# A change to a kernel

A Trainium2 kernel in raw Bass. Each change is traced through the code before it is run; then its result is given, and at the end why.

## The inputs

From the reference program:

~~~python
kernel_name = 'mk_prb_d4_jaxref_r8_4db829'
~~~

The reference program's inputs, by name, type and shape:

~~~text
L0_attn_x: float32 [4, 512, 256]
L0_attn_Wq: float32 [256, 256]
L0_attn_bq: float32 [256]
L0_attn_Wk: float32 [256, 256]
L0_attn_bk: float32 [256]
L0_attn_Wv: float32 [256, 256]
L0_attn_bv: float32 [256]
L0_attn_Wo: float32 [256, 256]
L0_attn_bo: float32 [256]
L0_ffn_w_gate_up: float32 [2048, 256]
L0_ffn_w_proj: float32 [256, 1024]
L1_attn_Wq: float32 [256, 256]
L1_attn_Wk: float32 [256, 256]
L1_attn_Wv: float32 [256, 256]
L1_attn_Wo: float32 [256, 256]
L1_attn_conv_w: float32 [256, 4]
L1_attn_conv_b: float32 [256]
L1_attn_Wig: float32 [256, 256]
L1_attn_b_ig: float32 [256]
L1_attn_Wog: float32 [256, 256]
L1_attn_b_og: float32 [256]
L1_attn_Wg: float32 [16, 256]
L1_attn_b_g: float32 [16]
L1_attn_gn_w: float32 [256]
L1_attn_gn_b: float32 [256]
L1_attn_mn_w: float32 [256]
L1_attn_mn_b: float32 [256]
L1_ffn_input_ids: int32 [4, 128]
L1_ffn_gate_w: float32 [16, 256]
L1_ffn_gate_b: float32 [16]
L1_ffn_W1: float32 [16, 176, 256]
L1_ffn_W3: float32 [16, 176, 256]
L1_ffn_W2: float32 [16, 256, 176]
L1_ffn_Ws1: float32 [176, 256]
L1_ffn_Ws3: float32 [176, 256]
L1_ffn_Ws2: float32 [256, 176]
L2_attn_wq: float32 [256, 256]
L2_attn_wk: float32 [256, 256]
L2_attn_wv: float32 [256, 256]
L2_attn_wo: float32 [256, 256]
L2_ffn_gate_cp: float32 [2033]
L2_ffn_up_cp: float32 [2033]
L2_ffn_down_cp: float32 [2033]
L3_attn_Wq: float32 [256, 256]
L3_attn_bq: float32 [256]
L3_attn_Wk: float32 [256, 256]
L3_attn_bk: float32 [256]
L3_attn_Wv: float32 [256, 256]
L3_attn_bv: float32 [256]
L3_attn_Wo: float32 [256, 256]
L3_attn_bo: float32 [256]
L3_ffn_router_w: float32 [8, 256]
L3_ffn_shared_gate: float32 [176, 256]
L3_ffn_shared_up: float32 [176, 256]
L3_ffn_shared_down: float32 [256, 176]
L3_ffn_w_gate: float32 [8, 176, 256]
L3_ffn_w_up: float32 [8, 176, 256]
L3_ffn_w_down: float32 [8, 256, 176]
~~~

## The kernel

This version passes the check below. Parts that the changes do not touch are left out, as marked.

~~~python
from contextlib import ExitStack
import numpy as np
import concourse.bass as bass
from concourse import mybir
from concourse.alu_op_type import AluOpType as ALU
ACT = mybir.ActivationFunctionType
AX = mybir.AxisListType
F32 = mybir.dt.float32
F32R = mybir.dt.float32r
BF16 = mybir.dt.bfloat16
I32 = mybir.dt.int32
U32 = mybir.dt.uint32
P = 128
BATCH, T, C = 4, 512, 256
KC = C // P
TT = T // P
NT = BATCH * TT
H, D = 16, 16
G = H // 4
STEPS = BATCH * G
STACK = 64
# ... lines 22 to 26 left out
HID = 4 * C
J = HID // P
I = 176
E1, CAP = 16, 128
SLOTS = E1 * CAP
E3 = 8
CH = E3 + E3 // 2
NEG = -1e30
class Count:
    def __init__(self, nc, ctx, name, by=1):
        self.sem, self.by, self.n, self.base = ctx.enter_context(nc.semaphore(name)), by, 0, 0
    def up(self):
        self.n += self.by
        return self.sem, self.by
    def now(self):
        return self.sem, self.n
    def at(self, events):
        return self.sem, self.base + events * self.by
class Banks:
# ... lines 46 to 52 left out
        at = {}
# ... lines 54 to 62 left out
    def tile(self, key):
        return self.psum[:, self.place[key][0], :]
# ... lines 65 to 67 left out
    def free(self, key):
        bank, turn = self.place[key]
        return self.emptied[bank], turn
    def fill(self, key):
        return self.filled[self.place[key][0]], 1
    def full(self, key):
        bank, turn = self.place[key]
        return self.filled[bank], turn
    def drain(self, key):
        return self.emptied[self.place[key][0]], 1
    def done(self, key):
        bank, turn = self.place[key]
# ... lines 80 to 85 stand in the diff
        out.append(item)
        if n % every == every - 1:
            out, side = out + side[:each], side[each:]
    return out + side
def carry_out(order, parts):
    for item in order:
        part = parts.get(item[0])
        if part is not None:
            part(*item[1:])
class Place:
    pass
# ... lines 97 to 101 left out
def turned(pe, out, blocks, ident):
    last = None
    for n, block in enumerate(blocks):
        last = pe.transpose(out[:, n * P:(n + 1) * P], block, ident)
    return last
class Kernel:
    def __init__(self, nc, ctx, d):
        self.nc, self.ctx, self.d = nc, ctx, d
# ... lines 110 to 117 stand in the diff
    def begin(self, order, rings):
        for c in self.counts.values():
            c.base = c.n
        self.banks.seat_all(order, rings)
EVENTS = ("dve_step", "act_step", "pool_step",
          "variance", "rstd", "normed", "high_cut", "low_cut", "gate_made", "tanh", "squared", "summed", "inverse_rms", "residual_added",
          "raw_made", "stacked", "k_extra_in", "rows_made", "weighed",
          "w16", "magnitude", "sign", "restored", "ternary_made",
# ... lines 126 to 132 stand in the diff
    out = w_out[:, :, :].rearrange("p (a b) c -> p a (b c)", b=2)
    return jobs + [(d["ffn0_out"][:, k, :], out[:, k, :]) for k in range(4)]
# ... lines 135 to 137 left out
def ternary_sync(k, st, jobs):
    sp, c = k.nc.sync, k.counts
    def ternary(n):
        if n >= DEPTH:
            sp.wait_ge(*c["w16"].at(n - DEPTH + 1))
        sp.dma_start(st.raw[n % DEPTH][:, :], jobs[n][0]).then_inc(*st.raw_in[n % DEPTH].up())
    carry_out(ternary_order(jobs), {"ternary": ternary})
def ternary_scalar(k, st, jobs):
    act, c = k.nc.scalar, k.counts
    def ternary(n):
# ... lines 148 to 151 left out
        act.copy(t.w16[:, :], st.raw[n % DEPTH][:, :]).then_inc(*c["w16"].up())
# ... lines 153 to 157 left out
    pe, c, banks = k.nc.tensor, k.counts, k.banks
    pe.wait_ge(*k.loads["constants_cast"].now())
    def ternary(n):
        key = ("ternary", n)
# ... lines 162 to 166 left out
    dve, c, banks = k.nc.vector, k.counts, k.banks
    def ternary(n):
        key, t = ("ternary", n), st.tern[n % DEPTH]
# ... lines 170 to 172 left out
        dve.scalar_tensor_tensor(t.mask[:, :], t.scale[:, :], 257.0 / 512, t.mag[:, :], ALU.mult, ALU.is_lt).then_inc(*c["dve_step"].up())
        dve.wait_ge(*c["dve_step"].now())
        dve.tensor_tensor(t.what[:, :], t.mask[:, :], t.scale[:, :], ALU.mult).then_inc(*c["dve_step"].up())
        dve.wait_ge(*c["dve_step"].now())
        dve.tensor_tensor(t.diff[:, :], t.what[:, :], t.mag[:, :], ALU.subtract).then_inc(*c["dve_step"].up())
# ... lines 178 to 191 left out
        sb = lambda *a: k.sb(ctx, *a)
        st = Place()
        ident, st.groups = sb("ident_loaded", [P, P]), sb("groups", [P, P], BF16)
        st.raw = [sb(f"tern_raw{i}", [P, 512]) for i in range(DEPTH)]
        st.raw_in = [k.load(f"tern_raw_in{i}") for i in range(DEPTH)]
        st.tern = []
# ... lines 198 to 209 left out
        nc.vector.tensor_copy(k.ident_r[:, :], ident[:, :]).then_inc(*c["dve_step"].up())
# ... lines 211 to 225 left out
def load_weights(k, n):
    loaded, at = k.load(f"weights{n}"), 0
    for name in weight_names(k.d, n):
        _, kc, m = k.d[name].shape
        k.w[name] = k.places[n % 2][:, at:at + kc * m].rearrange("p (k m) -> p k m", k=kc)
        at += kc * m
        k.nc.sync.dma_start(k.w[name], k.d[name]).then_inc(*loaded.up())
def stream_buffers(k, ctx):
    k.streams += 1
    sb = lambda name, *a: k.sb(ctx, f"{name}_{k.streams}", *a)
    st = Place()
    st.stats, st.moments, st.rstd = sb("stats", [P, TT, 6]), sb("moments", [P, TT, 2]), sb("rstd", [P, TT])
    st.xn, st.xnT, st.rowsT = sb("xn", [P, TT, C]), sb("xnT", [P, KC, T]), sb("rowsT", [P, KC, T])
    return st
def vector_stats(k, st, b):
    dve, c = k.nc.vector, k.counts
    for tt in range(TT):
        dve.bn_stats(st.stats[:, tt, :], k.x[:, b * TT + tt, :]).then_inc(*c["dve_step"].up())
    for tt in range(TT):
        dve.wait_ge(*c["dve_step"].now())
        dve.bn_aggr(st.moments[:, tt, :], st.stats[:, tt, :]).then_inc(*c["dve_step"].up())
    dve.wait_ge(*c["dve_step"].now())
    if b > 0:
        dve.wait_ge(*c["rstd"].at(b))
    dve.tensor_scalar(st.rstd[:, :], st.moments[:, :, 1], EPS, None, ALU.add).then_inc(*c["variance"].up())
def gpsimd_rstd(k, st, b):
    pool, c = k.nc.gpsimd, k.counts
    pool.wait_ge(*c["variance"].at(b + 1))
    pool.tensor_tensor(st.rstd[:, :], st.rstd[:, :], k.minus_half[:, 0:TT], ALU.pow).then_inc(*c["rstd"].up())
# ... lines 255 to 257 left out
    for tt in range(TT):
# ... lines 259 to 261 left out
    pe, banks = k.nc.tensor, k.banks
    turned(pe, banks.tile(key), [rows[:, tt, kc * P:(kc + 1) * P] for tt in range(TT)], k.ident).then_inc(*banks.fill(key))
def vector_add(k, x_turn, b, tt, key, psum, scale=None):
    dve, banks = k.nc.vector, k.banks
    xt = k.x[:, b * TT + tt, :]
    dve.wait_ge(*banks.full(key))
    if (b, tt) in x_turn:
# ... lines 269 to 273 left out
    x_turn[b, tt] = banks.done(key)
def attention_buffers(k, ctx, block):
    nc, c = k.nc, k.counts
    sb = lambda name, *a: k.sb(ctx, f"{name}_{block}", *a)
    st = Place()
    st.stats, st.moments, st.rstd = sb("stats", [P, TT, 6]), sb("moments", [P, TT, 2]), sb("rstd", [P, TT])
    st.xn, st.xnT, st.rowsT = sb("xn", [P, TT, C]), [sb(f"xnT{i}", [P, KC, T]) for i in range(2)], sb("rowsT", [P, KC, T])
    st.raw = sb("raw", [P, 2 * G, TT, 4 * D])
    st.stack = [sb(f"stack{i}", [P, 2 * K_ROWS + 3 * D]) for i in range(2)]
    st.qsT, st.ksT = ([sb(f"{n}sT{i}", [P, 2, T], F32R) for i in range(3)] for n in "qk")
    st.v = [sb(f"v{i}", [P, TT, H, 32]) for i in range(2)]
    st.max, st.inv_sum = sb("max", [P, 2, TT, 4]), sb("inv_sum", [P, H])
    st.probs = [sb(f"probs{i}", [P, 2, T]) for i in range(4)]
    st.acc_sb, st.heads_out = sb("acc_sb", [P, T]), sb("heads_out", [P, KC, TT, P])
    for engine, step, t, v in ((nc.vector, c["dve_step"], st.stack[0], st.v[0]), (nc.gpsimd, c["pool_step"], st.stack[1], st.v[1])):
# ... lines 289 to 314 left out
        at = (b + 1) * G
# ... lines 316 to 322 left out
    pe, c, banks = k.nc.tensor, k.counts, k.banks
    def turn_xn(b):
        key = ("turn_xn", b)
        pe.wait_ge(*banks.free(key))
        pe.wait_ge(*c["normed"].at((b + 1) * TT))
        for kc in range(KC):
# ... lines 329 to 331 left out
        key = ("proj", b, tt)
        pe.wait_ge(*banks.free(key))
        pe.wait_ge(*banks.done(("turn_xn", b)))
        tokens = [st.xnT[b % 2][:, kc, tt * P:(tt + 1) * P] for kc in range(KC)]
# ... lines 336 to 353 left out
        key = ("max", s, hp, qt)
# ... lines 355 to 367 left out
        key, q0 = ("score", s, kt, hp), kt * P if causal else 0
# ... lines 369 to 381 left out
        key, b, g, q0 = ("sum", s), s // G, s % G, kt * P if causal else 0
# ... lines 383 to 394 left out
        key = ("heads", s)
# ... lines 396 to 399 left out
        key = ("turn_heads", b)
        pe.wait_ge(*banks.free(key))
        pe.wait_ge(*banks.done(("heads", (b + 1) * G - 1)))
        for kc in range(KC):
# ... lines 404 to 406 left out
        key = ("out", b)
        pe.wait_ge(*banks.free(key))
        pe.wait_ge(*banks.done(("turn_heads", b)))
        for tt in range(TT):
# ... lines 411 to 415 left out
    act, c, banks = k.nc.scalar, k.counts, k.banks
    def turn_q(s):
        key = ("turn_q", s)
# ... lines 419 to 423 left out
        key = ("turn_k", s)
# ... lines 425 to 429 left out
        key = ("turn_max", s)
# ... lines 431 to 433 left out
        key, n, q0 = ("score", s, kt, hp), pair_no(s, kt, hp), kt * P if causal else 0
# ... lines 435 to 439 left out
        key = ("sum", s)
# ... lines 441 to 445 left out
        key = ("turn_heads", b)
# ... lines 447 to 452 left out
    dve, c, banks = k.nc.vector, k.counts, k.banks
# ... lines 454 to 460 left out
        key = ("proj", b, tt)
# ... lines 462 to 473 left out
        rows, b, g = st.stack[s % 2], s // G, s % G
        raw = st.raw[:, :, :, :].rearrange("p (s g) t e -> p s g (t e)", s=2)[:, :, g, :].rearrange("p s (n d) -> p s n d", d=D)
# ... lines 476 to 479 left out
        dve.tensor_copy(stacked(rows, 0, 0).bitcast(F32R), raw).then_inc(*c["dve_step"].up())
        dve.wait_ge(*c["dve_step"].now())
        dve.tensor_copy(stacked(rows, 2 * D, D).bitcast(F32R), raw).then_inc(*c["dve_step"].up())
        dve.tensor_tensor(stacked(rows, D, 2 * D).bitcast(F32R), raw, stacked(rows, 0, 0), ALU.subtract).then_inc(*c["stacked"].up())
    def max_(s, hp, qt):
        key, n = ("max", s, hp, qt), (qt + 1) * P
        top = st.max[:, s % 2, qt, 2 * hp:2 * hp + 2]
# ... lines 487 to 497 left out
        top = st.max[:, s % 2, :, :].rearrange("p t h -> p (t h)")
# ... lines 499 to 504 left out
        dve.tensor_scalar(cols[:, :, AUG + 2].bitcast(F32R), top, -1.0, None, ALU.mult).then_inc(*c["dve_step"].up())
# ... lines 506 to 508 left out
        key, b, g = ("heads", s), s // G, s % G
# ... lines 510 to 521 left out
        key, xt = ("out", b), k.x[:, b * TT:(b + 1) * TT, :]
# ... lines 523 to 527 left out
    pool, c, banks = k.nc.gpsimd, k.counts, k.banks
# ... lines 529 to 537 left out
    dve.tensor_scalar(bias[:, 0, :], bias[:, 0, :], 0.25, None, ALU.mult).then_inc(*c["dve_step"].up())
    dve.wait_ge(*loaded.now())
    dve.tensor_scalar(wqk[:, :, 0:C], wqk[:, :, 0:C], 0.25, None, ALU.mult).then_inc(*c["dve_step"].up())
# ... lines 541 to 544 left out
        at = b * G
# ... lines 546 to 557 left out
    sp, load, inbox = k.nc.sync, k.load("load0"), k.load("inbox_zeroed")
# ... lines 559 to 566 left out
    pe, c, banks = k.nc.tensor, k.counts, k.banks
# ... lines 568 to 573 left out
    def up(b, j):
        half(("up", b, j), b, HID + j * P)
    def mean_square(b):
        key = ("mean_square", b)
        pe.wait_ge(*banks.free(key))
        pe.wait_ge(*c["summed"].at((b + 1) * J))
        for tt in range(TT):
# ... lines 581 to 583 left out
        key = ("down", b, tt)
# ... lines 585 to 591 left out
    act, c, banks = k.nc.scalar, k.counts, k.banks
    act.wait_ge(*k.loads["inbox_zeroed"].now())
    def turn_xn(b):
        key = ("turn_xn", b)
# ... lines 596 to 601 left out
        key, n = ("gate", b, j), b * J + j
# ... lines 603 to 617 left out
    dve, c, banks = k.nc.vector, k.counts, k.banks
# ... lines 619 to 627 left out
    def up(b, j):
        key, h = ("up", b, j), st.h[(b * J + j) % 2][:, :]
        dve.wait_ge(*banks.full(key))
        dve.wait_ge(*banks.done(("gate", b, j)))
        dve.tensor_tensor(h, banks.tile(key), h, ALU.mult).then_inc(*banks.drain(key))
# ... lines 633 to 718 left out
    def up(b, j):
        half(("up", b, j), b, I + j * P, shared_rows(j))
# ... lines 721 to 728 left out
ROUTE = ("logits", "route_exp", "route_log", "route_score", "route_top", "route_weight", "count", "send")
# ... lines 730 to 1082 left out
    def up(b, j):
        key, h = ("up", b, j), st.hT[0:shared_rows(j), j, :]
        dve.wait_ge(*banks.full(key))
        dve.wait_ge(*banks.done(("gate", b, j)))
        dve.tensor_tensor(h, banks.tile(key)[0:shared_rows(j), :], h, ALU.mult).then_inc(*banks.drain(key))
# ... lines 1088 to 1093 left out
def block1_gpsimd(k, st, order, sent):
    pool, c, banks = k.nc.gpsimd, k.counts, k.banks
    def kv(b):
# ... lines 1097 to 1101 left out
        pool.tensor_tensor(st.inflow[:, :, :], st.qk[:, :, C:2 * C], st.v1[:, :, :], ALU.mult).then_inc(*c["kv"].up())
# ... lines 1103 to 1106 left out
    def send(b):
        pool.wait_ge(*c["slots_made"].at(b + 1))
        for tt in range(TT):
            for n in range(2):
# ... lines 1111 to 1117 stand in the diff
    for step in range(E1 + 3):
        out += [(stages[n], step - n) for n in (3, 2, 1, 0) if 0 <= step - n < E1]
# ... lines 1120 to 1146 stand in the diff
    def turn_hidden(e):
        key, h = ("turn_hidden", e), st.hidden[e % EXPERT_TURN]
        pe.wait_ge(*banks.free(key))
        pe.wait_ge(*banks.done(("unit", e)))
        pe.transpose(banks.tile(key)[:, 0:P], h[:, 0:P], k.ident)
        pe.transpose(banks.tile(key)[0:I - P, P:2 * P], h[:, P:I], k.ident).then_inc(*banks.fill(key))
    def expert_out(e):
        key, hT = ("expert_out", e), st.hT[e % EXPERT_TURN]
# ... lines 1155 to 1162 stand in the diff
        act.wait_ge(*banks.full(key))
        if e >= EXPERT_TURN:
            act.wait_ge(*banks.full(("unit", e - EXPERT_TURN)))
        act.copy(st.tokensT[e % EXPERT_TURN][:, :, :], banks.tile(key)[:, 0:C].rearrange("p (k t) -> p k t", k=KC)).then_inc(*banks.drain(key))
    def unit(e):
        key = ("unit", e)
        act.wait_ge(*banks.full(key))
        if e >= EXPERT_TURN:
            act.wait_ge(*banks.full(("turn_hidden", e - EXPERT_TURN)))
        act.activation(st.hidden[e % EXPERT_TURN][:, :], banks.tile(key)[:, 0:I], ACT.Silu).then_inc(*c["silu"].up())
# ... lines 1173 to 1181 stand in the diff
        dve.wait_ge(*c["silu"].at(e + 1))
        dve.tensor_tensor(h, banks.tile(key)[:, I:2 * I], h, ALU.mult).then_inc(*banks.drain(key))
    def turn_hidden(e):
        key, hT = ("turn_hidden", e), st.hT[e % EXPERT_TURN]
        dve.wait_ge(*banks.full(key))
        if e >= EXPERT_TURN:
# ... lines 1188 to 1194 stand in the diff
               ("gate_bias", [P, 2 * C], d["gate_bias"].partition_broadcast(P)), ("mn_w", [P, C], d["mn_w"].partition_broadcast(P)),
               ("mn_b", [P, C], d["mn_b"].partition_broadcast(P)), ("gn_w", [P, C], d["gn_w"].partition_broadcast(P)),
               ("gn_b", [P, C], d["gn_b"].partition_broadcast(P)), ("route_bias", [P, E1], d["route_bias"].partition_broadcast(P)),
               ("expert_iota", [P, E1], d["expert_iota"]), ("spare", [P, TT, 2], d["spare"]))
    tiles = {}
    for name, shape, source in sources:
        tiles[name] = k.sb(ctx, name, shape)
        nc.sync.dma_start(tiles[name][tuple([slice(None)] * len(shape))], source).then_inc(*load.up())
# ... lines 1203 to 1210 left out
    nc.sync.wait_ge(*load.now())
    nc.sync.wait_ge(*cast.now())
def route_buffers(k, ctx):
    sb, r = lambda *a: k.sb(ctx, *a), Place()
    r.logits, r.z, r.u, r.log, r.um1, r.scores, r.ranked = (sb(f"route_{n}", [P, TT * E1]) for n in ("logits", "z", "u", "log", "um1", "scores", "ranked"))
    r.top, r.top_at = sb("route_top", [P, TT, 8]), sb("route_top_at", [P, TT, 8], U32)
    r.expert, r.weight, r.position, r.fits = (sb(f"route_{n}", [P, TT, 2]) for n in ("expert", "weight", "position", "fits"))
# ... lines 1218 to 1233 stand in the diff
            block1_constants(k, st, ctx)
# ... lines 1235 to 1240 stand in the diff
            k.begin(order, BLOCK1_RINGS)
            x_turn = {}
            block1_tensor(k, st, order)
            block1_scalar(k, st, order)
            block1_vector(k, st, order, x_turn, sent)
# ... lines 1246 to 1349 stand in the diff
            main += [("scores", b, qt), ("turn_probs", b, qt)]
        main += [("context", b, mc) for mc in range(KC)] + [("out", b, tt) for tt in range(TT)]
        side = []
# ... lines 1353 to 1359 stand in the diff
BLOCK2_RINGS = {"turn_xn": SCORE, "proj": SCORE, "v": SCORE, "scores": PROB, "turn_probs": SCORE, "context": SCORE, "out": SCORE,
                "gate": GATE, "up": UP, "down": GATE}
def block2_tensor(k, st, order):
    pe, c, banks = k.nc.tensor, k.counts, k.banks
    wqk, wv, wo = (k.w[n] for n in ("wqk2", "wv2", "wo2"))
    def turn_xn(b, kc):
        key = ("turn_xn", b, kc)
        pe.wait_ge(*banks.free(key))
        pe.wait_ge(*c["normed"].at((b + 1) * TT))
        tensor_turn(k, st.xn, key, kc)
    def proj(b, part, mc):
        key, c0 = ("proj", b, part, mc), part * C + mc * P
# ... lines 1372 to 1374 left out
        products(pe, banks.tile(key), [(wqk[:, kc, c0:c0 + P], st.xnT[:, kc, :]) for kc in range(KC)]).then_inc(*banks.fill(key))
    def v(b, tt):
        key = ("v", b, tt)
        pe.wait_ge(*banks.free(key))
        products(pe, banks.tile(key)[:, 0:C], [(st.xnT[:, kc, tt * P:(tt + 1) * P], wv[:, kc, :]) for kc in range(KC)]).then_inc(*banks.fill(key))
    def scores(b, qt):
# ... lines 1381 to 1386 left out
    def turn_probs(b, qt):
# ... lines 1388 to 1390 left out
        turned(pe, banks.tile(key), [st.probs[:, qt, kt * P:(kt + 1) * P] for kt in range(TT)], k.ident).then_inc(*banks.fill(key))
# ... lines 1392 to 1412 left out
    def up(b, j):
        half(("up", b, j), b, HID + j * P)
# ... lines 1415 to 1422 left out
def block2_scalar(k, st, order):
    act, c, banks = k.nc.scalar, k.counts, k.banks
    def turn_xn(b, kc):
# ... lines 1426 to 1430 left out
        act.copy(st.xnT[:, kc, :], banks.tile(key)).then_inc(*banks.drain(key))
    def proj(b, part, mc):
# ... lines 1433 to 1436 left out
        act.copy((st.qT, st.kT)[part][:, mc, :], banks.tile(key)).then_inc(*banks.drain(key))
    def scores(b, qt):
# ... lines 1439 to 1442 left out
        act.activation(st.probs[:, qt, :], banks.tile(key), ACT.Exp, bias=st.top[:, qt:qt + 1], scale=1.0 / 16,
                       accum_out=st.total[:, qt:qt + 1]).then_inc(*banks.drain(key))
    def turn_probs(b, qt):
# ... lines 1446 to 1449 left out
        act.copy(st.probsT[:, :, qt * P:(qt + 1) * P], banks.tile(key).rearrange("p (k q) -> p k q", k=TT)).then_inc(*banks.drain(key))
    def context(b, mc):
# ... lines 1452 to 1455 left out
        act.copy(st.rowsT[:, mc, :], banks.tile(key)).then_inc(*banks.drain(key))
    def gate(b, j):
        key, n = ("gate", b, j), b * J + j
        act.wait_ge(*banks.full(key))
        if n >= 2:
            act.wait_ge(*c["hidden_low"].at(n - 1))
        act.activation(st.unit[:, j % 2, :], banks.tile(key), ACT.Tanh, scale=0.5).then_inc(*c["tanh"].up())
# ... lines 1463 to 1468 stand in the diff
                dve.wait_ge(*banks.full(("turn_xn", b - 1, kc)))
        vector_norm(k, st, b)
    def cut(b, kc):
        dve.wait_ge(*banks.done(("turn_xn", b, kc)))
        if b > 0:
            dve.wait_ge(*banks.full(("up", b - 1, J - 1)))
            dve.wait_ge(*c["low_cut"].at(b * KC))
        dve.tensor_copy(st.high[:, kc, :], st.xnT[:, kc, :]).then_inc(*c["high_cut"].up())
# ... lines 1477 to 1482 left out
    def scores(b, qt):
        key, top, total = ("scores", b, qt), st.top[:, qt:qt + 1], st.total[:, qt:qt + 1]
        dve.wait_ge(*banks.full(key))
        dve.tensor_reduce(top, banks.tile(key), AX.X, ALU.max).then_inc(*c["dve_step"].up())
        dve.wait_ge(*c["dve_step"].now())
        dve.tensor_scalar(top, top, -1.0 / 16, None, ALU.mult).then_inc(*c["top_found"].up())
    def turn_probs(b, qt):
        probs, total = st.probs[:, qt, :], st.total[:, qt:qt + 1]
        dve.wait_ge(*banks.done(("scores", b, qt)))
        dve.reciprocal(total, total).then_inc(*c["dve_step"].up())
        dve.wait_ge(*c["dve_step"].now())
        dve.tensor_scalar(probs, probs, total, None, ALU.mult).then_inc(*c["weighted"].up())
    def out(b, tt):
        vector_add(k, x_turn, b, tt, ("out", b, tt), banks.tile(("out", b, tt))[:, 0:C])
    def gate(b, j):
        key, h = ("gate", b, j), st.unit[:, j % 2, :]
        dve.wait_ge(*c["tanh"].at(b * J + j + 1))
        dve.scalar_tensor_tensor(h, h, 1.0, banks.tile(key), ALU.add, ALU.mult).then_inc(*banks.drain(key))
    def up(b, j):
        key, h = ("up", b, j), st.unit[:, j % 2, :]
        dve.wait_ge(*banks.full(key))
        dve.wait_ge(*banks.done(("gate", b, j)))
        dve.tensor_tensor(h, banks.tile(key), h, ALU.mult).then_inc(*banks.drain(key))
        dve.wait_ge(*banks.done(key))
        if b > 0:
            dve.wait_ge(*banks.full(("down", b - 1, TT - 1)))
# ... lines 1509 to 1518 stand in the diff
            pool.wait_ge(*banks.full(("up", b - 1, J - 1)))
        pool.tensor_tensor(st.low[:, kc, :], st.xnT[:, kc, :], st.high[:, kc, :].bitcast(F32), ALU.subtract).then_inc(*c["low_cut"].up())
    def up(b, j):
        pool.wait_ge(*c["hidden_high"].at(b * J + j + 1))
# ... lines 1523 to 1569 stand in the diff
    for b in range(BATCH):
        at = b * G
        first, step = (at - G + 1.40, 0.15) if b > 0 else (-2.9, 0.05)
# ... lines 1573 to 1577 left out
        for n, (name, _, j) in enumerate(units):
            first = at + (0.42 + 0.21 * n if n < 4 else 1.23 + 0.21 * (n - 4))
# ... lines 1580 to 1584 left out
def block3_sync(k, st, order):
    sp, c, banks = k.nc.sync, k.counts, k.banks
    def comb(b):
        sp.wait_ge(*banks.done(("comb", b)))
# ... lines 1589 to 1813 left out
def build(nc, d, out):
    with ExitStack() as ctx:
# ... lines 1816 to 1824 left out
        k.inbox = nc.dram_tensor("inbox", (SLOTS + 2 * BATCH * T, C), F32).ap()
        k.outbox = nc.dram_tensor("outbox", (SLOTS, C), F32).ap()
        k.comb = [nc.dram_tensor(f"comb{b}", (E3, T), BF16).ap() for b in range(BATCH)]
        k.slots, k.slot_weights = sb("slots", [P, BATCH * 2 * TT], I32), sb("slot_weights", [P, BATCH * 2 * TT])
        with ExitStack() as weights:
            k.w_in, k.w_out = k.sb(weights, "ffn0_in", [P, KC, 2 * HID], F32R), k.sb(weights, "ffn0_out", [P, J, C], F32R)
            setup(k)
            block0(k)
# ... lines 1833 to 1840 stand in the diff
        nc.sync.wait_ge(*stored.now())
def chunked(a):
    return np.ascontiguousarray(a.reshape(-1, P, a.shape[-1]).transpose(1, 0, 2))
def constants():
    i = np.arange(P)
    ident = np.eye(P, dtype=np.float32)
# ... lines 1847 to 1852 left out
    high = (bits & np.uint32(0xFFFFF000)).view(np.float32)
# ... lines 1854 to 1860 left out
    q, powers, crossed = spline_tables()
# ... lines 1862 to 1868 left out
def spline_places():
    points, n = 2033, HID * C
    t = np.linspace(0.0, points - 1.0, n, dtype=np.float64)
    i = np.clip(np.floor(t).astype(np.int64), 0, points - 2)
    first = i[::P]
    return points, t, i.reshape(-1, P), first
def spline_tables():
    points, t, i, first = spline_places()
# ... lines 1877 to 1967 left out
~~~

## The check

Each version is built for the chip and then run in the instruction-level simulator with its race detector on. The run must end, and the outputs must be finite and agree with the reference within bounds. A version can fail by a data race, a semaphore race, a deadlock, NaN or inf, wrong values, a read of memory that it has not written, or a refusal by the build. The simulator fills memory that was never written with NaN and refuses most reads of bytes that still belong to an earlier tile.

## Change 1, to the kernel above

~~~diff
--- before.py
+++ after.py
@@ -80,6 +80,7 @@
         return self.emptied[bank], turn + 1
 PROB, SCORE, GATE, UP = (0, 1), (2, 3, 4), (7,), (5,)
 SCORES, WORK, SUMS, SINGLE = (0,), (2, 4), (6,), (7,)
+SPLINE_BANKS = (5, 7)
 def blend(main, side, every, each=1):
     out, side = [], list(side)
     for n, item in enumerate(main):
@@ -110,8 +111,8 @@
         self.banks = Banks(nc, ctx, ctx.enter_context(nc.psum_tensor("bank", [P, 8, 512], F32)))
         self.counts = {name: Count(nc, ctx, name) for name in EVENTS}
         self.loads, self.streams = {}, 0
-    def sb(self, ctx, name, shape, dt=F32):
-        return ctx.enter_context(self.nc.sbuf_tensor(name, shape, dt))
+    def sb(self, ctx, name, shape, dt=F32, side=None):
+        return ctx.enter_context(self.nc.sbuf_tensor(name, shape, dt, side=side))
     def load(self, name):
         self.loads[name] = Count(self.nc, self.ctx, name, 16)
         return self.loads[name]
@@ -126,7 +127,7 @@
           "convolved", "conv_made", "queried", "kv", "gates_made", "norm_squared", "norm_summed", "norm_rooted", "inflow_made",
           "centred", "group_squared", "group_summed", "group_rooted", "group_scaled", "group_weighted", "gated",
           "route_exp", "route_plus", "route_log", "softplus", "route_scores", "load_made", "slots_made", "silu",
-          "cubics", "spline_split", "combined", "top_found", "weighted", "hidden_high", "hidden_low",
+          "cubics", "cubic_high", "spline_split", "combined", "top_found", "weighted", "hidden_high", "hidden_low",
           "x16", "sine", "cosine", "rotated", "comb_made", "hidden16")
 def ternary_jobs(d, w_in, w_out):
     jobs = [(d["ffn0_in"][:, k, c:c + 512], w_in[:, k, c:c + 512]) for k in range(KC) for c in range(0, 2 * HID, 512)]
@@ -1111,7 +1112,79 @@
                 pool.indirect_dma_start(k.inbox[:, :], bass.IndirectOffsetOnAxis(ap=st.route.slots[:, tt, n:n + 1], axis=0),
                                         st.xn[:, tt, :], None).then_inc(*sent.up())
     carry_out(order, {"stats": lambda b: gpsimd_rstd(k, st, b), "kv": kv, "group_scale": group_scale, "send": send})
-EXPERT_TURN = 8
+RUNS, SPLINE_W, SPLINE_K = 2 * HID, 512, 16
+SPLINE_INNER = (KC, KC, J)
+def spline_order():
+    out = [("points", 0), ("points", 1)]
+    for n in range(3):
+        out += [("run", n, c0, part) for c0 in range(0, RUNS, SPLINE_W) for part in range(2)] + [("split", n)]
+        if n == 0:
+            out.append(("points", 2))
+    return out
+def blend_after(first, main, n, every):
+    return first[:n] + blend(main, first[n:], every)
+def joined(*parts):
+    return {name: part for some in parts for name, part in some.items()}
+SPLINE_RINGS = {"run": SPLINE_BANKS}
+def spline_tensor(k, st):
+    pe, c, banks = k.nc.tensor, k.counts, k.banks
+    def run(n, c0, part):
+        key, r0 = ("run", n, c0, part), 64 * (n % 2) + 32 * part
+        pe.wait_ge(*banks.free(key))
+        pe.wait_ge(*c["cubics"].at(n + 1))
+        pe.matmul(banks.tile(key), st.powers[r0:r0 + SPLINE_K, :], st.points[r0:r0 + SPLINE_K, c0:c0 + SPLINE_W],
+                  start=True, stop=True).then_inc(*banks.fill(key))
+    return {"run": run}
+def spline_target(st, n, c0):
+    inner = SPLINE_INNER[n]
+    dest = st.raw[:, :].rearrange("p (c o) -> p c o", c=inner).rearrange("p c o -> p o c")
+    return dest[:, c0 // inner:(c0 + SPLINE_W) // inner, :], lambda ap: ap.rearrange("p (o c) -> p o c", c=inner)
+def spline_halves(ffn2, n):
+    w_in, w_out = ffn2
+    return ([w[:, :, 0:HID] for w in w_in], [w[:, :, HID:2 * HID] for w in w_in], [w[:, :, :] for w in w_out])[n]
+def spline_grid(st, n):
+    return st.raw[:, :].rearrange("p (c o) -> p c o", c=SPLINE_INNER[n])
+def spline_scalar(k, st, ffn2):
+    act, c, banks = k.nc.scalar, k.counts, k.banks
+    def run(n, c0, part):
+        key = ("run", n, c0, part)
+        if part == 0:
+            target, grid = spline_target(st, n, c0)
+            act.wait_ge(*banks.full(key))
+            if n > 0:
+                act.wait_ge(*c["spline_split"].at(n))
+            act.copy(target, grid(banks.tile(key))).then_inc(*banks.drain(key))
+    def split(n):
+        for c0 in range(0, RUNS, SPLINE_W):
+            act.wait_ge(*banks.done(("run", n, c0, 1)))
+        act.copy(spline_halves(ffn2, n)[0], spline_grid(st, n)).then_inc(*c["cubic_high"].up())
+    return {"run": run, "split": split}
+def spline_vector(k, st):
+    dve, c, banks = k.nc.vector, k.counts, k.banks
+    def points(n):
+        rows = slice(64 * (n % 2), 64 * (n % 2) + 48)
+        if n == 0:
+            dve.wait_ge(*st.q_in.now())
+        dve.wait_ge(*st.points_in.at(2 if n < 2 else 3))
+        dve.tensor_tensor(st.points[rows, :], st.points[rows, :], st.q[rows, :], ALU.mult).then_inc(*c["cubics"].up())
+    def run(n, c0, part):
+        key = ("run", n, c0, part)
+        if part == 1:
+            target, grid = spline_target(st, n, c0)
+            if (n, c0) == (0, 0):
+                dve.wait_ge(*st.loaded.now())
+            dve.wait_ge(*banks.full(key))
+            dve.wait_ge(*banks.done(("run", n, c0, 0)))
+            dve.copy_predicated(target, grid(st.crossed[:, c0:c0 + SPLINE_W]), grid(banks.tile(key))).then_inc(*banks.drain(key))
+    return {"points": points, "run": run}
+def spline_gpsimd(k, st, ffn2):
+    pool, c = k.nc.gpsimd, k.counts
+    def split(n):
+        high, low = spline_halves(ffn2, n)
+        pool.wait_ge(*c["cubic_high"].at(n + 1))
+        pool.tensor_tensor(low, spline_grid(st, n), high.bitcast(F32), ALU.subtract).then_inc(*c["spline_split"].up())
+    return {"split": split}
+EXPERT_TURN, EXPERT_RESULTS = 3, 4
 def experts_order():
     stages = ("turn_tokens", "unit", "turn_hidden", "expert_out")
     out = []
@@ -1120,27 +1193,42 @@
     return out
 EXPERTS_RINGS = {"turn_tokens": SCORE, "unit": PROB, "turn_hidden": SCORE, "expert_out": PROB}
 EXPERT_LOADS = 4
+EXPERTS_AT_ONCE = E1 // EXPERT_LOADS
 def experts_sync(k, st, order, sent, out):
-    sp, banks = k.nc.sync, k.banks
+    sp, c, banks, d = k.nc.sync, k.counts, k.banks, k.d
     sp.wait_ge(*sent.now())
-    per = E1 // EXPERT_LOADS
-    for n, load in enumerate(st.tokens_in):
-        sp.dma_start(st.tokens[:, n * per:(n + 1) * per, :], k.inbox[n * per * CAP:(n + 1) * per * CAP, :].rearrange("(e p) c -> p e c", p=P)).then_inc(*load.up())
+    def tokens(n):
+        part = k.inbox[n * EXPERTS_AT_ONCE * CAP:(n + 1) * EXPERTS_AT_ONCE * CAP, :]
+        if n >= 2:
+            sp.wait_ge(*banks.full(("turn_tokens", (n - 1) * EXPERTS_AT_ONCE - 1)))
+        sp.dma_start(st.tokens[n % 2][:, :, :], part.rearrange("(e p) c -> p e c", p=P)).then_inc(*st.tokens_in[n % 2].up())
+    def points(n):
+        if n == 2:
+            sp.wait_ge(*banks.full(("run", 0, RUNS - SPLINE_W, 1)))
+            sp.wait_ge(*banks.full(("run", 0, RUNS - SPLINE_W, 0)))
+            sp.dma_start(st.points[0:48, :], d["points2"]).then_inc(*st.points_in.up())
     def expert_out(e):
         sp.wait_ge(*banks.done(("expert_out", e)))
-        sp.dma_start(k.outbox[e * CAP:(e + 1) * CAP, :], st.result[:, e, :]).then_inc(*out.up())
-    carry_out(order, {"expert_out": expert_out})
-    sp.wait_ge(*out.now())
-def experts_tensor(k, st, order):
+        sp.dma_start(k.outbox[e * CAP:(e + 1) * CAP, :], st.result[:, e % EXPERT_RESULTS, :]).then_inc(*out[e % EXPERT_RESULTS].up())
+        if e % EXPERTS_AT_ONCE == 0 and e // EXPERTS_AT_ONCE + 2 < EXPERT_LOADS:
+            tokens(e // EXPERTS_AT_ONCE + 2)
+    tokens(0)
+    tokens(1)
+    carry_out(order, {"expert_out": expert_out, "points": points})
+    for o in out:
+        sp.wait_ge(*o.now())
+def experts_tensor(k, st):
     pe, c, banks = k.nc.tensor, k.counts, k.banks
-    pe.wait_ge(*k.loads["experts1_loaded"].now())
     def turn_tokens(e):
         key = ("turn_tokens", e)
         pe.wait_ge(*banks.free(key))
-        pe.wait_ge(*st.tokens_in[e * EXPERT_LOADS // E1].now())
-        turned(pe, banks.tile(key), [st.tokens[:, e, kc * P:(kc + 1) * P] for kc in range(KC)], k.ident).then_inc(*banks.fill(key))
+        load = e // EXPERTS_AT_ONCE
+        pe.wait_ge(*st.tokens_in[load % 2].at(load // 2 + 1))
+        turned(pe, banks.tile(key), [st.tokens[load % 2][:, e % EXPERTS_AT_ONCE, kc * P:(kc + 1) * P] for kc in range(KC)], k.ident).then_inc(*banks.fill(key))
     def unit(e):
         key = ("unit", e)
+        if e == 0:
+            pe.wait_ge(*k.loads["experts1_loaded"].now())
         pe.wait_ge(*banks.free(key))
         pe.wait_ge(*banks.done(("turn_tokens", e)))
         products(pe, banks.tile(key)[:, 0:2 * I], [(st.tokensT[e % EXPERT_TURN][:, kc, :], st.w_in[:, e * KC + kc, :]) for kc in range(KC)]).then_inc(*banks.fill(key))
@@ -1155,8 +1243,8 @@
         pe.wait_ge(*banks.free(key))
         pe.wait_ge(*banks.done(("turn_hidden", e)))
         products(pe, banks.tile(key)[:, 0:C], [(hT[0:shared_rows(j), j, :], st.w_out[0:shared_rows(j), e * 2 + j, :]) for j in range(2)]).then_inc(*banks.fill(key))
-    carry_out(order, {"turn_tokens": turn_tokens, "unit": unit, "turn_hidden": turn_hidden, "expert_out": expert_out})
-def experts_scalar(k, st, order):
+    return {"turn_tokens": turn_tokens, "unit": unit, "turn_hidden": turn_hidden, "expert_out": expert_out}
+def experts_scalar(k, st, out):
     act, c, banks = k.nc.scalar, k.counts, k.banks
     def turn_tokens(e):
         key = ("turn_tokens", e)
@@ -1173,9 +1261,11 @@
     def expert_out(e):
         key = ("expert_out", e)
         act.wait_ge(*banks.full(key))
-        act.copy(st.result[:, e, :], banks.tile(key)[:, 0:C]).then_inc(*banks.drain(key))
-    carry_out(order, {"turn_tokens": turn_tokens, "unit": unit, "expert_out": expert_out})
-def experts_vector(k, st, order):
+        if e >= EXPERT_RESULTS:
+            act.wait_ge(*out[e % EXPERT_RESULTS].at(e // EXPERT_RESULTS))
+        act.copy(st.result[:, e % EXPERT_RESULTS, :], banks.tile(key)[:, 0:C]).then_inc(*banks.drain(key))
+    return {"turn_tokens": turn_tokens, "unit": unit, "expert_out": expert_out}
+def experts_vector(k, st):
     dve, c, banks = k.nc.vector, k.counts, k.banks
     def unit(e):
         key, h = ("unit", e), st.hidden[e % EXPERT_TURN][:, :]
@@ -1188,7 +1278,7 @@
             dve.wait_ge(*banks.full(("expert_out", e - EXPERT_TURN)))
         dve.tensor_copy(hT[:, 0, :], banks.tile(key)[:, 0:P])
         dve.tensor_copy(hT[0:I - P, 1, :], banks.tile(key)[0:I - P, P:2 * P]).then_inc(*banks.drain(key))
-    carry_out(order, {"unit": unit, "turn_hidden": turn_hidden})
+    return {"unit": unit, "turn_hidden": turn_hidden}
 def block1_constants(k, st, ctx):
     nc, d, load = k.nc, k.d, k.load("load1")
     sources = (("conv_w", [P, KC, 4], d["conv_w"]), ("conv_b", [P, KC], d["conv_b"]), ("gamma_bias", [P, KC], d["gamma_bias"]),
@@ -1218,16 +1308,18 @@
     r.slots, r.total = sb("route_slots", [P, TT, 2], I32), sb("route_total", [P, TT])
     r.onehot, r.prod, r.load = sb("route_onehot", [P, TT, 2, E1]), sb("route_prod", [P, TT, 2, E1]), sb("route_load", [P, TT, E1], BF16)
     return r
-def block1(k):
+def block1(k, late):
     nc, d, c = k.nc, k.d, k.counts
     with ExitStack() as outer:
         w_in, w_out = k.sb(outer, "experts1_in", [P, E1 * KC, 2 * I]), k.sb(outer, "experts1_out", [P, E1 * 2, C])
         sent = k.load("sent")
+        points, points_in = k.sb(outer, "points", [112, RUNS]), k.load("points_in")
         with ExitStack() as ctx:
             sb = lambda *a: k.sb(ctx, *a)
             st = stream_buffers(k, ctx)
-            st.inflow, st.normed, st.v1, st.squares = (sb(f"{n}1", [P, TT, C]) for n in ("inflow", "normed", "v", "squares"))
+            st.inflow, st.normed, st.v1 = (sb(f"{n}1", [P, TT, C]) for n in ("inflow", "normed", "v"))
             st.qk, st.qk_squares, st.gates = sb("qk1", [P, TT, 2 * C]), sb("qk_squares", [P, TT, 2 * C]), sb("gates1", [P, TT, 2 * C])
+            st.squares = st.qk_squares[:, :, :].rearrange("p t c -> p (t c)")[:, 0:TT * C].rearrange("p (t c) -> p t c", c=C)
             st.conv, st.gamma, st.memT = sb("conv", [P, KC, T]), sb("gamma", [P, KC, T]), sb("memT", [P, KC, T])
             st.norms, st.group_mean, st.group_var = sb("norms", [P, TT, 2 * H]), sb("group_mean", [P, TT * H]), sb("group_var", [P, TT * H])
             st.hT, st.route = sb("hT1", [P, 2, T]), route_buffers(k, ctx)
@@ -1235,6 +1327,8 @@
             nc.sync.wait_ge(*k.loads["inbox_zeroed"].now())
             loaded = k.load("experts1_loaded")
             nc.all_engine_barrier()
+            for n in range(2):
+                nc.sync.dma_start(points[64 * n:64 * n + 48, :], d[f"points{n}"]).then_inc(*points_in.up())
             nc.sync.dma_start(w_in[:, :, :], d["experts1_in"]).then_inc(*loaded.up())
             nc.sync.dma_start(w_out[:, :, :], d["experts1_out"]).then_inc(*loaded.up())
             order = block1_order()
@@ -1246,104 +1340,35 @@
             block1_gpsimd(k, st, order, sent)
             nc.sync.wait_ge(*sent.now())
             nc.all_engine_barrier()
+        k.ffn2 = [[k.sb(late, f"ffn2_{n}_{part}", shape, F32R, "right") for part in ("high", "low")]
+                  for n, shape in (("in", [P, KC, 2 * HID]), ("out", [P, J, C]))]
         with ExitStack() as ctx:
             sb = lambda *a: k.sb(ctx, *a)
             st = Place()
             st.w_in, st.w_out = w_in, w_out
-            st.tokens, st.result = sb("expert_tokens", [P, E1, C]), sb("expert_result", [P, E1, C])
+            st.tokens, st.result = [sb(f"expert_tokens{i}", [P, EXPERTS_AT_ONCE, C]) for i in range(2)], sb("expert_result", [P, EXPERT_RESULTS, C])
             st.tokensT, st.hT = ([sb(f"expert_{n}T{i}", [P, 2, P]) for i in range(EXPERT_TURN)] for n in "xh")
             st.hidden = [sb(f"expert_h{i}", [P, I]) for i in range(EXPERT_TURN)]
-            st.tokens_in = [k.load(f"expert_tokens_in{i}") for i in range(EXPERT_LOADS)]
-            order = experts_order()
-            k.begin(order, EXPERTS_RINGS)
-            experts_sync(k, st, order, sent, k.load("expert_stored"))
-            experts_tensor(k, st, order)
-            experts_scalar(k, st, order)
-            experts_vector(k, st, order)
+            st.tokens_in = [k.load(f"expert_tokens_in{i}") for i in range(2)]
+            st.points, st.points_in, st.raw = points, points_in, sb("spline_raw", [P, RUNS])
+            st.powers, st.loaded, st.q_in = sb("powers", [112, P]), k.load("spline_loaded"), k.load("spline_q_in")
+            st.q, st.crossed = k.places[1][:, 0:RUNS], k.places[1][:, RUNS:2 * RUNS].bitcast(I32)
+            for n in range(2):
+                nc.sync.dma_start(st.q[64 * n:64 * n + 48, :], d["spline_q"]).then_inc(*st.q_in.up())
+            nc.sync.dma_start(st.powers[0:48, :], d["spline_powers"]).then_inc(*st.loaded.up())
+            nc.sync.dma_start(st.powers[64:112, :], d["spline_powers"]).then_inc(*st.loaded.up())
+            nc.sync.dma_start(st.crossed, d["spline_crossed"]).then_inc(*st.loaded.up())
+            order = blend_after(spline_order(), experts_order(), 4, 2)
+            out = [k.load(f"expert_stored{i}") for i in range(EXPERT_RESULTS)]
+            k.begin(order, EXPERTS_RINGS | SPLINE_RINGS)
+            experts_sync(k, st, order, sent, out)
+            carry_out(order, experts_tensor(k, st) | spline_tensor(k, st))
+            carry_out(order, joined(experts_scalar(k, st, out), spline_scalar(k, st, k.ffn2)))
+            carry_out(order, joined(experts_vector(k, st), spline_vector(k, st)))
+            carry_out(order, spline_gpsimd(k, st, k.ffn2))
             nc.all_engine_barrier()
-RUNS, SPLINE_W, SPLINE_K = 2 * HID, 512, 16
-SPLINE_INNER = (KC, KC, J)
-def spline_order():
-    out, combined = [("points", 0)], [("combine", t, n) for n in range(2) for t in range(NT)]
-    for n in range(3):
-        if n + 1 < 3:
-            out.append(("points", n + 1))
-        runs = [("run", n, c0, part) for c0 in range(0, RUNS, SPLINE_W) for part in range(2)]
-        out += (blend(runs, combined, 1, 4) if n == 2 else runs) + [("split", n)]
-    return out
-SPLINE_RINGS = {"run": PROB}
-def run_no(n, c0, part):
-    return (n * RUNS + c0) // SPLINE_W * 2 + part
-def spline_sync(k, st, order):
-    sp, c, d = k.nc.sync, k.counts, k.d
-    for t, n in ((st.powers, "spline_powers"), (st.crossed, "spline_crossed"), (st.q, "spline_q")):
-        sp.dma_start(t[:, :], d[n]).then_inc(*st.loaded.up())
-    def points(n):
-        if n == 2:
-            sp.wait_ge(*k.banks.full(("run", 0, RUNS - SPLINE_W, 1)))
-        sp.dma_start(st.points[n % 2][:, :], d[f"points{n}"]).then_inc(*st.points_in[n % 2].up())
-        if n == 1:
-            load_weights(k, 3)
-    carry_out(order, {"points": points})
-def spline_tensor(k, st, order):
-    pe, c, banks = k.nc.tensor, k.counts, k.banks
-    def run(n, c0, part):
-        key, r0 = ("run", n, c0, part), 32 * part
-        pe.wait_ge(*banks.free(key))
-        pe.wait_ge(*c["cubics"].at(n + 1))
-        pe.matmul(banks.tile(key), st.powers[r0:r0 + SPLINE_K, :], st.points[n % 2][r0:r0 + SPLINE_K, c0:c0 + SPLINE_W],
-                  start=True, stop=True).then_inc(*banks.fill(key))
-    carry_out(order, {"run": run})
-def spline_target(st, n, c0):
-    inner = SPLINE_INNER[n]
-    dest = st.raw[n % 2][:, :].rearrange("p (c o) -> p c o", c=inner).rearrange("p c o -> p o c")
-    return dest[:, c0 // inner:(c0 + SPLINE_W) // inner, :], lambda ap: ap.rearrange("p (o c) -> p o c", c=inner)
-def spline_scalar(k, st, order):
-    act, c, banks = k.nc.scalar, k.counts, k.banks
-    def run(n, c0, part):
-        key = ("run", n, c0, part)
-        if part == 0:
-            target, grid = spline_target(st, n, c0)
-            act.wait_ge(*banks.full(key))
-            if n == 2:
-                act.wait_ge(*c["spline_split"].at(1))
-            act.copy(target, grid(banks.tile(key))).then_inc(*banks.drain(key))
-    carry_out(order, {"run": run})
-def spline_vector(k, st, order):
-    dve, c, banks = k.nc.vector, k.counts, k.banks
-    dve.wait_ge(*st.loaded.now())
-    def points(n):
-        dve.wait_ge(*st.points_in[n % 2].at(n // 2 + 1))
-        dve.tensor_tensor(st.points[n % 2][:, :], st.points[n % 2][:, :], st.q[:, :], ALU.mult).then_inc(*c["cubics"].up())
-    def run(n, c0, part):
-        key = ("run", n, c0, part)
-        if part == 1:
-            target, grid = spline_target(st, n, c0)
-            dve.wait_ge(*banks.full(key))
-            dve.wait_ge(*banks.done(("run", n, c0, 0)))
-            dve.copy_predicated(target, grid(st.crossed[:, c0:c0 + SPLINE_W]), grid(banks.tile(key))).then_inc(*banks.drain(key))
-    def combine(t, n):
-        at = 2 * t + n
-        if t == 0:
-            dve.wait_ge(*st.fetched.now())
-            if n == 1:
-                dve.wait_ge(*c["combined"].now())
-        dve.scalar_tensor_tensor(k.x[:, t, :], st.rows[:, at, :], k.slot_weights[:, at:at + 1], k.x[:, t, :], ALU.mult, ALU.add).then_inc(*c["combined"].up())
-    def split(n):
-        raw = st.raw[n % 2][:, :].rearrange("p (c o) -> p c o", c=SPLINE_INNER[n])
-        high, low = ((w[:, :, 0:HID] for w in st.w_in), (w[:, :, HID:2 * HID] for w in st.w_in), (w[:, :, :] for w in st.w_out))[n]
-        dve.wait_ge(*banks.done(("run", n, RUNS - SPLINE_W, 1)))
-        dve.wait_ge(*banks.done(("run", n, RUNS - 2 * SPLINE_W, 1)))
-        dve.tensor_copy(high, raw).then_inc(*c["dve_step"].up())
-        dve.wait_ge(*c["dve_step"].now())
-        dve.tensor_tensor(low, raw, high.bitcast(F32), ALU.subtract).then_inc(*c["spline_split"].up())
-    carry_out(order, {"points": points, "run": run, "combine": combine, "split": split})
-def spline_gpsimd(k, st):
-    for n in range(NT * 2):
-        k.nc.gpsimd.indirect_dma_start(st.rows[:, n, :], None, k.outbox[:, :],
-                                       bass.IndirectOffsetOnAxis(ap=k.slots[:, n:n + 1], axis=0)).then_inc(*st.fetched.up())
 def block2_order():
-    out = [("stats", 0), ("norm", 0)] + [("turn_xn", 0, kc) for kc in range(KC)] + [("cut", 0, kc) for kc in range(KC)]
+    out = [("fetch", 0), ("combine", 0), ("stats", 0), ("norm", 0)] + [("turn_xn", 0, kc) for kc in range(KC)] + [("cut", 0, kc) for kc in range(KC)]
     for b in range(BATCH):
         main = [("proj", b, part, mc) for part in range(2) for mc in range(KC)] + [("v", b, tt) for tt in range(TT)]
         for qt in range(TT):
@@ -1353,7 +1378,8 @@
         for j in range(J):
             side += [("gate", b, j), ("up", b, j)]
         if b + 1 < BATCH:
-            side += [("stats", b + 1), ("norm", b + 1)] + [("turn_xn", b + 1, kc) for kc in range(KC)] + [("cut", b + 1, kc) for kc in range(KC)]
+            main = [("fetch", b + 1)] + main
+            side += [("combine", b + 1), ("stats", b + 1), ("norm", b + 1)] + [("turn_xn", b + 1, kc) for kc in range(KC)] + [("cut", b + 1, kc) for kc in range(KC)]
         side += [("down", b, tt) for tt in range(TT)]
         out += blend(main, side, 1)
     return out
@@ -1463,6 +1489,15 @@
     carry_out(order, {"turn_xn": turn_xn, "proj": proj, "scores": scores, "turn_probs": turn_probs, "context": context, "gate": gate})
 def block2_vector(k, st, order, x_turn):
     dve, c, banks = k.nc.vector, k.counts, k.banks
+    def combine(b):
+        dve.wait_ge(*st.fetched[b % 2].at(b // 2 * 2 * TT + 2 * TT))
+        for n in range(2):
+            if n == 1:
+                dve.wait_ge(*c["combined"].now())
+            for tt in range(TT):
+                at, xt = 2 * (b * TT + tt) + n, k.x[:, b * TT + tt, :]
+                dve.scalar_tensor_tensor(xt, st.rows[b % 2][:, 2 * tt + n, :], k.slot_weights[:, at:at + 1], xt, ALU.mult, ALU.add).then_inc(*c["combined"].up())
+        dve.wait_ge(*c["combined"].now())
     def norm(b):
         if b > 0:
             for kc in range(KC):
@@ -1509,10 +1544,17 @@
         dve.tensor_copy(st.h_high[:, j, :], h).then_inc(*c["hidden_high"].up())
     def down(b, tt):
         vector_add(k, x_turn, b, tt, ("down", b, tt), banks.tile(("down", b, tt))[:, 0:C], 0.5)
-    carry_out(order, {"stats": lambda b: vector_stats(k, st, b), "norm": norm, "cut": cut, "v": v, "scores": scores, "turn_probs": turn_probs, "out": out,
+    carry_out(order, {"combine": combine, "stats": lambda b: vector_stats(k, st, b), "norm": norm, "cut": cut, "v": v, "scores": scores, "turn_probs": turn_probs, "out": out,
                       "gate": gate, "up": up, "down": down})
 def block2_gpsimd(k, st, order):
     pool, c, banks = k.nc.gpsimd, k.counts, k.banks
+    def fetch(b):
+        if b >= 2:
+            pool.wait_ge(*c["combined"].at((b - 1) * 2 * TT))
+        for n in range(2 * TT):
+            at = b * 2 * TT + n
+            pool.indirect_dma_start(st.rows[b % 2][:, n, :], None, k.outbox[:, :],
+                                    bass.IndirectOffsetOnAxis(ap=k.slots[:, at:at + 1], axis=0)).then_inc(*st.fetched[b % 2].up())
     def cut(b, kc):
         pool.wait_ge(*c["high_cut"].at(b * KC + kc + 1))
         if b > 0:
@@ -1523,47 +1565,29 @@
         if b > 0:
             pool.wait_ge(*banks.full(("down", b - 1, TT - 1)))
         pool.tensor_tensor(st.h_low[:, j, :], st.unit[:, j % 2, :], st.h_high[:, j, :].bitcast(F32), ALU.subtract).then_inc(*c["hidden_low"].up())
-    carry_out(order, {"stats": lambda b: gpsimd_rstd(k, st, b), "cut": cut, "up": up})
+    carry_out(order, {"fetch": fetch, "stats": lambda b: gpsimd_rstd(k, st, b), "cut": cut, "up": up})
 def block2(k):
     nc = k.nc
-    with ExitStack() as weights:
-        w_in, w_out = ([k.sb(weights, f"ffn2_{n}_{part}", shape, F32R) for part in ("high", "low")]
-                       for n, shape in (("in", [P, KC, 2 * HID]), ("out", [P, J, C])))
-        with ExitStack() as ctx:
-            sb = lambda *a: k.sb(ctx, *a)
-            st = Place()
-            st.w_in, st.w_out = w_in, w_out
-            st.rows, st.fetched = sb("expert_rows", [P, NT * 2, C]), k.load("fetched")
-            st.powers, st.crossed, st.q = sb("powers", [48, P]), sb("crossed", [P, RUNS], I32), sb("spline_q", [48, RUNS])
-            st.loaded, st.points_in = k.load("spline_loaded"), [k.load(f"points_in{i}") for i in range(2)]
-            st.points, st.raw = [sb(f"points{i}", [48, RUNS]) for i in range(2)], [sb(f"spline_raw{i}", [P, RUNS]) for i in range(2)]
-            order = spline_order()
-            k.begin(order, SPLINE_RINGS)
-            spline_gpsimd(k, st)
-            spline_sync(k, st, order)
-            spline_tensor(k, st, order)
-            spline_scalar(k, st, order)
-            spline_vector(k, st, order)
-            nc.sync.wait_ge(*k.loads["weights2"].now())
-            nc.all_engine_barrier()
-        with ExitStack() as ctx:
-            sb = lambda *a: k.sb(ctx, *a)
-            st = stream_buffers(k, ctx)
-            st.w_in, st.w_out = w_in, w_out
-            st.qT, st.kT, st.v = sb("qT2", [P, KC, T]), sb("kT2", [P, KC, T]), sb("v2", [P, TT, C])
-            st.probs, st.probsT = sb("probs2", [P, TT, T]), sb("probsT", [P, TT, T])
-            st.top, st.total = sb("top2", [P, TT]), sb("total2", [P, TT])
-            st.high, st.low = sb("xnT_high2", [P, KC, T], F32R), sb("xnT_low2", [P, KC, T], F32R)
-            st.unit = sb("unit2", [P, 2, T])
-            st.h_high, st.h_low = (sb(f"h2_{n}", [P, J, T], F32R) for n in ("high", "low"))
-            order = block2_order()
-            k.begin(order, BLOCK2_RINGS)
-            x_turn = {}
-            block2_tensor(k, st, order)
-            block2_scalar(k, st, order)
-            block2_vector(k, st, order, x_turn)
-            block2_gpsimd(k, st, order)
-            nc.all_engine_barrier()
+    with ExitStack() as ctx:
+        sb = lambda *a: k.sb(ctx, *a)
+        st = stream_buffers(k, ctx)
+        st.w_in, st.w_out = k.ffn2
+        st.rows, st.fetched = [sb(f"expert_rows{i}", [P, 2 * TT, C]) for i in range(2)], [k.load(f"fetched{i}") for i in range(2)]
+        st.qT, st.kT, st.v = sb("qT2", [P, KC, T]), sb("kT2", [P, KC, T]), sb("v2", [P, TT, C])
+        st.probs, st.probsT = sb("probs2", [P, TT, T]), sb("probsT", [P, TT, T])
+        st.top, st.total = sb("top2", [P, TT]), sb("total2", [P, TT])
+        st.high, st.low = sb("xnT_high2", [P, KC, T], F32R), sb("xnT_low2", [P, KC, T], F32R)
+        st.unit = sb("unit2", [P, 2, T])
+        st.h_high, st.h_low = (sb(f"h2_{n}", [P, J, T], F32R) for n in ("high", "low"))
+        load_weights(k, 3)
+        order = block2_order()
+        k.begin(order, BLOCK2_RINGS)
+        x_turn = {}
+        block2_tensor(k, st, order)
+        block2_scalar(k, st, order)
+        block2_vector(k, st, order, x_turn)
+        block2_gpsimd(k, st, order)
+        nc.all_engine_barrier()
 def block3_order():
     timed = [(-3.0, ("stats", 0)), (-2.99, ("norm", 0)), (-2.98, ("turn_xn", 0)), (-2.97, ("residual", 0))]
     timed += [(-2.6, ("stats", 1)), (-2.5, ("norm", 1)), (-2.0, ("turn_xn", 1)), (-1.9, ("residual", 1))] + attention_timed()
@@ -1833,8 +1857,9 @@
         k.places.append(sb("weights_1", [P, max(size(1), size(3))]))
         load_weights(k, 1)
         load_weights(k, 2)
-        block1(k)
-        block2(k)
+        with ExitStack() as late:
+            block1(k, late)
+            block2(k)
         block3(k)
         stored = k.load("stored")
         nc.sync.dma_start(out.rearrange("b (t p) c -> p (b t) c", p=P), k.x[:, :, :]).then_inc(*stored.up())
~~~

### Trace

1. The diff hunk by hunk.
- `SPLINE_BANKS = (5, 7)` is a new ring of PSUM banks.
- `sb` gains `side`, which is passed to `sbuf_tensor`.
- `EVENTS` gains `cubic_high`.
- The spline moves from block 2 into the expert phase of block 1. `points` becomes one [112, 2048] tile, `powers` is [112, 128], and there is one `raw`. `split` goes to ACT and Pool.
- Expert buffers shrink: two token buffers of 4 experts, 4 result slots, `EXPERT_TURN` 3.
- `squares` becomes a view of `qk_squares`.
- `k.ffn2` (high and low, in and out) is allocated on the right, in `late`.
- `q` and `crossed` now live in `k.places[1]`. Their loads use `q_in` and `loaded`.
- Block 2 loses its spline phase. `fetch` and `combine` become stages per batch, with two `rows` buffers. `load_weights(k, 3)` moves to the head of block 2.

2. Token loads. `tokens(0)` and `tokens(1)` are issued first. `tokens(2)` comes after the store of expert 0 and waits for `full(("turn_tokens", 3))`, the last read of buffer 0. `tokens(3)` comes after the store of expert 4 and waits for expert 7. PE waits `tokens_in[load % 2].at(load // 2 + 1)`: load 0 needs 16, load 2 needs 32 on the same semaphore. Load 2 starts only after PE has finished with load 0, so two loads do not mix on one count.
Could sync block the chain? At step 3 the order is `expert_out 0`, `turn_hidden 1`, `unit 2`, `turn_tokens 3`. Sync waits for an item slightly later in the order, but `turn_tokens 3` needs only load 0 and a free bank. The store of expert 0 is issued before that wait. No cycle results.

3. Result slots. ACT at e = 4 waits `out[0].at(1)`, that is 16, which the store of expert 0 supplies. At e = 8 it waits 32, at e = 12 it waits 48. One semaphore per slot means no mixing. This holds for the last trip too (e = 15, slot 3, wait 48).

4. `EXPERT_TURN` 3. Unit e writes `hidden[e % 3]` on ACT after `full(("turn_hidden", e - 3))`. `turn_tokens` on ACT waits for `full(("unit", e - 3))`. DVE `turn_hidden` waits for `full(("expert_out", e - 3))`. All reads of the slot are therefore over before the rewrite.

5. Row groups and banks of the runs. `r0 = 64 * (n % 2) + 32 * part` gives 0 and 32 for n = 0, 64 and 96 for n = 1, 0 and 32 for n = 2. K is 16, so rows 96 to 111 end inside 112. Row tiles start at legal quadrants. Experts use banks 0 to 4, so 5 and 7 are apart. A bank is refilled only after `banks.free(key)`, so two row tiles cannot write one bank together.

6. `points` on DVE. For n = 0 the rows are 0 to 47, for n = 1 they are 64 to 111. Both inputs, `st.points[rows]` and `st.q[rows]`, start on the same quadrant. It waits `q_in.now()` (32 at trace time, two loads) and `points_in.at(2)` (32). For n = 2 it waits 48, and sync issues that load only after both last runs of n = 0 are full, so the PE reads of rows 0 to 47 are over. `points` is covered.

7. Who orders `powers` with the matmul? The writers are
`nc.sync.dma_start(st.powers[0:48, :], d["spline_powers"]).then_inc(*st.loaded.up())` and the same for rows 64 to 111. They raise `st.loaded`, not `st.q_in`.
The reader is PE: `pe.matmul(banks.tile(key), st.powers[r0:r0 + SPLINE_K, :], ...)`, behind only `pe.wait_ge(*banks.free(key))` and `pe.wait_ge(*c["cubics"].at(n + 1))`.
`cubics` reaches 1 after `points(0)` on DVE, whose waits are `q_in` and `points_in`. The removed `spline_vector` began with `dve.wait_ge(*st.loaded.now())` before any `points`, so `cubics` used to carry that order to PE. In the new code the wait on `loaded` stands in DVE's `run` for `(n, c0) == (0, 0)` and `part == 1`, after PE has been released.

8. Could another PE wait stand before run 0? `blend_after(spline_order(), experts_order(), 4, 2)` keeps the first four items as they are: `points 0`, `points 1`, `run (0, 0, 0)`, `run (0, 0, 1)`. PE has nothing to do for the points, so its first work in this phase is `run (0, 0, 0)`. `turn_tokens 0` with its wait on `tokens_in` comes later. The barrier precedes the loads, since they are issued after it.
Could DMA order on sync's queue help? The two `q` loads are issued before `powers`, so completion of `q` says nothing about a later load. The Trainium skill's page on DMA bandwidth and descriptors states that completion is not FIFO per issuing engine and that only the full 16 means all data landed. The read of `powers` rows 0 to 15 and the DMA write are unordered on every schedule.

9. Does this show as stale data first? DVE multiplies 2048 fp32 elements after `q_in`, at 1 element per cycle about 2 µs, while `powers` is a small load issued right behind `q`. The bytes will probably have landed, so NaN is less likely than a report of the race itself.

10. `crossed`. DVE reads it in `copy_predicated` after its wait on `loaded.now()`, which is 48 (two `powers`, one `crossed`). That access is ordered, so the wait was moved for `crossed` and left `powers` without one.

11. `raw`. ACT and DVE write it; `split` on ACT waits every `done(("run", n, c0, 1))`; Pool waits `cubic_high`. For n > 0 ACT waits `spline_split.at(n)` before rewriting. Pool's read and ACT's own read are both over by then.

12. Removed waits in block 2. The old spline phase ended with `nc.sync.wait_ge(*k.loads["weights2"].now())` and a barrier. Both go with the block. The printed head of `block2_tensor` has `wqk, wv, wo = ...` followed at once by `def turn_xn`, and `v(b, tt)`, printed whole, waits only for its bank before reading `wv`. A wait in lines 1372 to 1374 or in block 1's unprinted lines is not visible, so this is a second possible race, not a certain one.

13. `fetch` and `combine`. Batch b adds 8 × 16 to `fetched[b % 2]`; `fetched[b % 2].at(b // 2 * 8 + 8)` gives 128 for b = 0 and 1, and 256 for b = 2 and 3. Fetch 2 waits `combined.at(8)`, the end of batch 0's combine. The increments do not mix. The outbox stores are awaited by sync before the barrier.

14. Space. `late` adds 49152 bytes per partition beside the expert weights (45056 + 32768), but the sizes of `places` and the persistent tiles are not all printed, so no total can be formed. Whether `places[1]` holds 4096 columns is also not printed.

15. Weighing. The missing order between the `powers` loads and the first matmul is certain on every schedule and is met at the first spline run, before the possible `weights2` race in block 2. An uninitialised read is possible only if the load is late. The forecast is a data race on SBUF in `powers`.

Verdict before the run: it fails with a data race (chance of passing: 5 in 100).

### Result

The version failed with a data race.

~~~text
RaceCondition: Single-core race (core 0)
READ(powers) without proper synchronization with prior op WRITE(powers) that updates spline_loaded to 16, but this READ only waited on spline_loaded >= 0. The prior op is SDMA packets on HWDGE queue of SP (qSPDynamicHW) engines 0,1,2,3,4,5,6,7,8,9,10,11,12,13,14,15 (#57 on engine 0).
Prior Instruction I-8813 :  SP DMACopy out=[dt.float32@powers_set:[[128, 48], [1, 128]]] in=[dt.float32@in_spline_powers_set:[[128, 48], [1, 128]]] queue=qSPDynamicHW mode=Copy oob_is_err=True cce_op=AluOpType.bypass single_packet=False ant_dge_precooked=True  update:S[spline_loaded]+=16
Current Instruction I-8864 :  PE Matmult wait:S[cubics]>=1 out=[dt.float32@bank_set+2560:[[4096, 128], [1, 512]]] in=[dt.float32@points_set:[[2048, 16], [1, 512]], dt.float32@powers_set:[[128, 16], [1, 128]]] start_tensor_calc=True stop_tensor_calc=True tile_size=(32, 128) tile_position=(0, 0)  update:S[bank5_filled]++1
~~~

## Trying a fix

Step 7 found this fault. The message's WRITE(powers) updating spline_loaded to 16 is the rows 0:48 load; its PE Matmult waiting cubics>=1 is run (0, 0, 0), which waits for 0 of 48. PE needs all three loads. Step 12's dropped weights2 wait is restored too.

~~~diff
--- before.py
+++ after.py
@@ -1129,4 +1129,5 @@
 def spline_tensor(k, st):
     pe, c, banks = k.nc.tensor, k.counts, k.banks
+    pe.wait_ge(*st.loaded.now())
     def run(n, c0, part):
         key, r0 = ("run", n, c0, part), 64 * (n % 2) + 32 * part
@@ -1367,4 +1368,5 @@
             carry_out(order, joined(experts_vector(k, st), spline_vector(k, st)))
             carry_out(order, spline_gpsimd(k, st, k.ffn2))
+            nc.sync.wait_ge(*k.loads["weights2"].now())
             nc.all_engine_barrier()
 def block2_order():
~~~

spline_tensor is called after the three loads are issued, so now() gives 48 and PE waits for both halves of powers before any run. Those loads depend on no PE work, so no cycle arises. Sync's wait before the barrier orders weights2 for block 2 as before, on loads issued long earlier. No space is added. The risk left is a later fault in block 2 or block 3 that the first race hid, likely in left-out lines. Chance of passing: 83 in 100.

The patched version passed the check.

The pass confirms the missing order on `powers`; the patch, not run on a chip, cures it. "PE needs all three loads" is wrong: PE reads only the two `powers` loads, and 48 is needed because `crossed` shares their semaphore. PE's first runs therefore also wait for the `crossed` load, which PE never reads. DVE's wait is now redundant. The `weights2` wait rests on left-out lines, so its need is not proven.

## Why change 1 failed

The rule comes from the message and the Trainium skill's DMA page: a reader of what a DMA writes needs a wait that shows it complete, only the full count on a DMA's semaphore means that all its data has landed, and completion on SP's queue is not FIFO. Before change 1, `spline_vector` began with `dve.wait_ge(*st.loaded.now())`, ahead of every `points`, so `cubics` carried that order to PE. By that page a chip could read stale `powers`; no chip run shows it.

The trace in hindsight. The forecast was right, and by the right cause. Steps 7 and 8 decided it, and both hold. Step 9 guessed the timing, and its view that the race itself would be reported held.

Step 12's doubt about `weights2` rested on left-out lines. The patched version passed with that wait put back, which does not show that it was missing: a left-out line may already cover the reads. Step 14 formed no space total; the build accepted both the failing and the patched version.

To carry over. When a change splits one load semaphore in two or moves its wait to a later stage, list every tile that semaphore counts and check that each engine's first read still follows the wait, including readers such as PE that had it only through another engine's count.
